# A change to a kernel

A Trainium2 kernel in Tile for eight cores. Each change is traced through the code before it is run; then its result is given, and at the end why.

## The inputs

From the reference program:

~~~python
kernel_name = 'mk_flamingo_gated_d1_seqx_r2_437b8b'
~~~

The reference program's inputs, by name, type and shape, before any split over the cores:

~~~text
x: bfloat16 [8, 1024, 512]
ctx_768: bfloat16 [8, 1024, 384]
g_xattn: bfloat16 [1]
g_ffn: bfloat16 [1]
L0_xattn_Wq: bfloat16 [512, 512]
L0_xattn_Wk: bfloat16 [384, 512]
L0_xattn_Wv: bfloat16 [384, 512]
L0_xattn_Wo: bfloat16 [512, 512]
L0_xattn_bo: bfloat16 [512]
L0_ffn_Wq: bfloat16 [512, 512]
L0_ffn_bq: bfloat16 [512]
L0_ffn_Wk: bfloat16 [512, 512]
L0_ffn_bk: bfloat16 [512]
L0_ffn_Wv: bfloat16 [512, 512]
L0_ffn_bv: bfloat16 [512]
L0_ffn_Wp: bfloat16 [512, 512]
L0_ffn_bp: bfloat16 [512]
L0_ffn_Wr: bfloat16 [15, 512]
L0_ffn_br: bfloat16 [15]
L0_ffn_Ws: bfloat16 [2, 512]
L0_ffn_bs: bfloat16 [2]
L0_ffn_temperature: bfloat16 [16, 1, 1]
L0_ffn_query_embedding: bfloat16 [16, 1, 32]
~~~

## The kernel

This version passes the check below.

~~~python
from concourse import bass, mybir
from concourse.masks import make_identity
BF = mybir.dt.bfloat16
F32 = mybir.dt.float32
I32 = mybir.dt.int32
AF = mybir.ActivationFunctionType
ALU = mybir.AluOpType
AX = mybir.AxisListType
GROUPS = [list(range(8))]
LN_EPS = 1e-5
F_SHIFT = -28.0
def input_shard_spec():
    allc = ("core_a", "core_b", "hbm")
    return {"x": (allc, None, None), "ctx_768": (allc, None, None)}
def exact_path(tc, ins, out):
    nc = tc.nc
    V, S, T, G, SP = nc.vector, nc.scalar, nc.tensor, nc.gpsimd, nc.sync
    gd = nc.dram_tensor("gath_exact", [8, 128, 4096], BF)
    def bcast(ap, p=128):
        return ap.unsqueeze(0).to_broadcast([p] + list(ap.shape))
    with tc.sbuf_pool(name="ec", bufs=1) as ec, tc.sbuf_pool(name="ew", bufs=2) as ew, \
            tc.psum_pool(name="es", bufs=2) as es, tc.psum_pool(name="et", bufs=1) as et, \
            tc.psum_pool(name="em", bufs=2) as em:
        def load(nm, shape, src, tag=None):
            t = ec.tile(shape, BF, name=nm, tag=tag or nm)
            SP.dma_start(out=t[:], in_=src)
            return t
        def load_w(nm, a):
            return load("e_" + nm, [128, a, 512], ins[nm][:, :].rearrange("(a p) o -> p a o", p=128), tag=f"wl{a}")
        def load_b(nm, ap, n):
            return load("e_" + nm, [128, n], bcast(ap))
        x_sb = load("e_x", [128, 8, 512], ins["x"][0].rearrange("(t p) d -> p t d", p=128))
        c_sb = load("e_c", [128, 8, 384], ins["ctx_768"][0].rearrange("(t p) d -> p t d", p=128))
        ident = ec.tile([128, 128], BF, name="e_id")
        make_identity(nc, ident[:])
        nhalf = ec.tile([128, 16], F32, name="e_nh")
        V.memset(nhalf[:], -0.5)
        g2 = ec.tile([128, 2], BF, name="e_g2")
        SP.dma_start(out=g2[:, 0:1], in_=bcast(ins["g_xattn"][:]))
        SP.dma_start(out=g2[:, 1:2], in_=bcast(ins["g_ffn"][:]))
        tg = ec.tile([128, 2], F32, name="e_tg")
        S.activation(tg[:], g2[:], AF.Exp, scale=2.0)
        V.tensor_scalar(tg[:], tg[:], 1.0, None, op0=ALU.add)
        V.reciprocal(tg[:], tg[:])
        V.tensor_scalar(tg[:], tg[:], -2.0, 1.0, op0=ALU.mult, op1=ALU.add)
        tm = load_b("L0_ffn_temperature", ins["L0_ffn_temperature"][:, 0, 0], 16)
        sp = ec.tile([128, 16], F32, name="e_sp")
        V.scalar_tensor_tensor(sp[:], tm[:], -1.0, tm[:], op0=ALU.mult, op1=ALU.min)
        S.activation(sp[:], sp[:], AF.Exp)
        S.activation(sp[:], sp[:], AF.Ln, bias=1.0)
        V.scalar_tensor_tensor(sp[:], tm[:], 0.0, sp[:], op0=ALU.max, op1=ALU.add)
        V.tensor_scalar(sp[:], sp[:], 32.0 ** -0.5, None, op0=ALU.mult)
        def tpose(dst, srcs, p=128):
            pt = et.tile([128, 8, 128], BF, name="e_tp")
            for i, s in enumerate(srcs):
                T.transpose(pt[:, i, 0:p], s, ident[0:p, 0:p])
            V.tensor_copy(dst, pt[:, 0:len(srcs), 0:p])
        def rows_T(dst, src, n):
            for t in range(8):
                tpose(dst[:, :, t * 128:(t + 1) * 128], [src[:, t, i * 128:(i + 1) * 128] for i in range(n)])
        def norm_T(dst, src):
            for t in range(8):
                st = ew.tile([128, 6], F32, name="e_st")
                mv = ew.tile([128, 2], F32, name="e_mv")
                V.bn_stats(st[:], src[:, t, :])
                V.bn_aggr(mv[:], st[:])
                rs = ew.tile([128, 1], F32, name="e_rs")
                G.tensor_scalar(rs[:], mv[:, 1:2], 1.0, LN_EPS, op0=ALU.mult, op1=ALU.add)
                G.tensor_tensor(rs[:], rs[:], nhalf[:, 0:1], op=ALU.pow)
                xn = ew.tile([128, 512], BF, name="e_xn")
                V.tensor_scalar(xn[:], src[:, t, :], mv[:, 0:1], rs[:], op0=ALU.subtract, op1=ALU.mult)
                tpose(dst[:, :, t * 128:(t + 1) * 128], [xn[:, i * 128:(i + 1) * 128] for i in range(4)])
        def cols(dst, w, n, src):
            for ct in range(4):
                for c in range(2):
                    p = em.tile([128, 512], F32, name="e_pj")
                    for i in range(n):
                        T.matmul(p[:], w[:, i, ct * 128:(ct + 1) * 128], src[:, i, c * 512:(c + 1) * 512],
                                 start=i == 0, stop=i == n - 1)
                    V.tensor_copy(dst[:, ct, c * 512:(c + 1) * 512], p[:])
        def rows(src, w, n, evac):
            for t in range(8):
                p = em.tile([128, 512], F32, name="e_pj")
                for i in range(n):
                    T.matmul(p[:], src[:, i, t * 128:(t + 1) * 128], w[:, i, :], start=i == 0, stop=i == n - 1)
                evac(t, p)
        def attend(dst, qT, kT, v, nh, hd, scale):
            for t in range(8):
                for h in range(nh):
                    r0, ct = (h * hd) % 128, (h * hd) // 128
                    s = es.tile([128, 1024], F32, name="e_s")
                    for c in range(2):
                        T.matmul(s[:, c * 512:(c + 1) * 512], qT[r0:r0 + hd, ct, t * 128:(t + 1) * 128],
                                 kT[r0:r0 + hd, ct, c * 512:(c + 1) * 512], start=True, stop=True)
                    nb = ew.tile([128, 1], F32, name="e_nb")
                    V.tensor_reduce(nb[:], s[:], axis=AX.X, op=ALU.max)
                    V.tensor_scalar(nb[:], nb[:], -scale, None, op0=ALU.mult)
                    p = ew.tile([128, 1024], BF, name="e_p")
                    sm = ew.tile([128, 1], F32, name="e_sm")
                    S.activation(p[:], s[:], AF.Exp, bias=nb[:], scale=scale, accum_out=sm[:])
                    V.reciprocal(sm[:], sm[:])
                    pT = ew.tile([128, 8, 128], BF, name="e_pT")
                    tpose(pT[:], [p[:, k * 128:(k + 1) * 128] for k in range(8)])
                    o = em.tile([128, 512], F32, name="e_pj")
                    for k in range(8):
                        T.matmul(o[:, 0:hd], pT[:, k, :], v[:, k, h * hd:(h + 1) * hd], start=k == 0, stop=k == 7)
                    V.tensor_scalar(dst[:, t, h * hd:(h + 1) * hd], o[:, 0:hd], sm[:], None, op0=ALU.mult)
        cT = ec.tile([128, 3, 1024], BF, name="e_cT")
        xT = ec.tile([128, 4, 1024], BF, name="e_xT")
        qT = ec.tile([128, 4, 1024], BF, name="e_qT")
        kT = ec.tile([128, 4, 1024], BF, name="e_kT")
        v = ec.tile([128, 8, 512], BF, name="e_v")
        o = ec.tile([128, 8, 512], BF, name="e_o")
        x2 = ec.tile([128, 8, 512], F32, name="e_x2")
        rows_T(cT, c_sb, 3)
        norm_T(xT, x_sb)
        cols(qT, load_w("L0_xattn_Wq", 4), 4, xT)
        cols(kT, load_w("L0_xattn_Wk", 3), 3, cT)
        rows(cT, load_w("L0_xattn_Wv", 3), 3, lambda t, p: V.tensor_copy(v[:, t, :], p[:]))
        attend(o, qT, kT, v, 8, 64, 64 ** -0.5)
        rows_T(xT, o, 4)
        bo = load_b("L0_xattn_bo", ins["L0_xattn_bo"][:], 512)
        def add_x(t, p):
            V.tensor_tensor(x2[:, t, :], p[:], bo[:], op=ALU.add)
            V.scalar_tensor_tensor(x2[:, t, :], x2[:, t, :], tg[:, 0:1], x_sb[:, t, :], op0=ALU.mult, op1=ALU.add)
        rows(xT, load_w("L0_xattn_Wo", 4), 4, add_x)
        norm_T(xT, x2)
        def load_wT(nm):
            w = load_w(nm, 4)
            wT = ec.tile([128, 4, 512], BF, name="e_wT", tag="wT")
            for it in range(4):
                tpose(wT[:, it, :].rearrange("p (a o) -> p a o", a=4), [w[:, a, it * 128:(it + 1) * 128] for a in range(4)])
            return wT
        bias = {n: load_b(f"L0_ffn_{n}", ins[f"L0_ffn_{n}"][:], 512) for n in ("bq", "bk", "bv", "bp")}
        qe = load_b("L0_ffn_query_embedding", ins["L0_ffn_query_embedding"][:, 0, :].flatten(), 512)
        def heads(ap):
            return ap.rearrange("p (h d) -> p h d", d=32)
        def q_row(t, p):
            q = ew.tile([128, 512], F32, name="e_q")
            V.tensor_tensor(q[:], p[:], bias["bq"][:], op=ALU.add)
            sq = ew.tile([128, 512], F32, name="e_sq")
            V.tensor_tensor(sq[:], q[:], q[:], op=ALU.mult)
            n = ew.tile([128, 16], F32, name="e_n")
            V.tensor_reduce(n[:], heads(sq[:]), axis=AX.X, op=ALU.add)
            G.tensor_tensor(n[:], n[:], nhalf[:], op=ALU.pow)
            V.tensor_tensor(heads(q[:]), heads(q[:]), n[:].unsqueeze(2).to_broadcast([128, 16, 32]), op=ALU.mult)
            V.tensor_tensor(o[:, t, :], q[:], qe[:], op=ALU.add)
        rows(xT, load_wT("L0_ffn_Wq"), 4, q_row)
        rows_T(qT, o, 4)
        def k_row(t, p):
            q = ew.tile([128, 512], F32, name="e_q")
            V.tensor_tensor(q[:], p[:], bias["bk"][:], op=ALU.add)
            V.tensor_tensor(heads(o[:, t, :]), heads(q[:]), sp[:].unsqueeze(2).to_broadcast([128, 16, 32]), op=ALU.mult)
        rows(xT, load_wT("L0_ffn_Wk"), 4, k_row)
        rows_T(kT, o, 4)
        rows(xT, load_wT("L0_ffn_Wv"), 4, lambda t, p: V.tensor_tensor(v[:, t, :], p[:], bias["bv"][:], op=ALU.add))
        attend(o, qT, kT, v, 16, 32, 1.0)
        rows_T(xT, o, 4)
        wrs = ec.tile([17, 512], BF, name="e_wrs")
        SP.dma_start(out=wrs[0:15, :], in_=ins["L0_ffn_Wr"][:, :])
        SP.dma_start(out=wrs[15:17, :], in_=ins["L0_ffn_Ws"][:, :])
        brs = ec.tile([128, 17], BF, name="e_brs")
        SP.dma_start(out=brs[:, 0:15], in_=bcast(ins["L0_ffn_br"][:]))
        SP.dma_start(out=brs[:, 15:17], in_=bcast(ins["L0_ffn_bs"][:]))
        wrsT = ec.tile([128, 4, 17], BF, name="e_wrsT")
        tpose(wrsT[:], [wrs[:, i * 128:(i + 1) * 128] for i in range(4)], 17)
        g = ec.tile([128, 8], F32, name="e_g")
        def gate(t, p):
            l = ew.tile([128, 17], F32, name="e_l")
            V.tensor_tensor(l[:], p[:, 0:17], brs[:], op=ALU.add)
            m8 = ew.tile([128, 8], F32, name="e_m8")
            V.max(m8[:], l[:, 0:15])
            m2 = ew.tile([128, 1], F32, name="e_m2")
            V.tensor_reduce(m2[:], l[:, 15:17], axis=AX.X, op=ALU.max)
            e = ew.tile([128, 20], F32, name="e_e")
            V.tensor_scalar(e[:, 0:15], l[:, 0:15], m8[:, 0:1], None, op0=ALU.subtract)
            V.tensor_scalar(e[:, 15:18], m8[:, 0:3], m8[:, 0:1], None, op0=ALU.subtract)
            V.tensor_scalar(e[:, 18:20], l[:, 15:17], m2[:], None, op0=ALU.subtract)
            S.activation(e[:], e[:], AF.Exp)
            sm = ew.tile([128, 3], F32, name="e_s3")
            V.tensor_reduce(sm[:, 0:1], e[:, 0:15], axis=AX.X, op=ALU.add)
            V.tensor_reduce(sm[:, 1:2], e[:, 18:20], axis=AX.X, op=ALU.add)
            V.tensor_reduce(sm[:, 2:3], e[:, 15:18], axis=AX.X, op=ALU.add)
            V.reciprocal(sm[:, 0:2], sm[:, 0:2])
            sw = ew.tile([128, 2], F32, name="e_sw")
            V.tensor_scalar(sw[:], e[:, 18:20], sm[:, 1:2], None, op0=ALU.mult)
            a = ew.tile([128, 2], F32, name="e_a")
            V.tensor_tensor(a[:, 0:1], sm[:, 2:3], sm[:, 0:1], op=ALU.mult)
            V.scalar_tensor_tensor(a[:, 0:1], a[:, 0:1], 3.0, sw[:, 1:2], op0=ALU.mult, op1=ALU.mult)
            V.tensor_reduce(a[:, 1:2], sw[:], axis=AX.X, op=ALU.add)
            V.scalar_tensor_tensor(a[:, 0:1], a[:, 1:2], sw[:, 0:1], a[:, 0:1], op0=ALU.mult, op1=ALU.add)
            V.tensor_scalar(g[:, t:t + 1], a[:, 0:1], 2.0, None, op0=ALU.mult)
        for t in range(8):
            p = em.tile([128, 512], F32, name="e_pj")
            for i in range(4):
                T.matmul(p[:, 0:17], xT[:, i, t * 128:(t + 1) * 128], wrsT[:, i, :], start=i == 0, stop=i == 3)
            gate(t, p)
        def fin(t, p):
            q = ew.tile([128, 512], F32, name="e_q")
            V.scalar_tensor_tensor(q[:], p[:], g[:, t:t + 1], bias["bp"][:], op0=ALU.mult, op1=ALU.add)
            V.scalar_tensor_tensor(o[:, t, :], q[:], tg[:, 1:2], x2[:, t, :], op0=ALU.mult, op1=ALU.add)
        rows(xT, load_wT("L0_ffn_Wp"), 4, fin)
        with tc.collective(replica_groups=GROUPS, shared_outs=[gd[:, :, :]], sems=1) as cc:
            (recv,) = cc.sems
            inc = cc.remote_dma_broadcast_einops(gd[:, :, :], o[:].rearrange("p t c -> p (t c)"),
                                                 remote_sem=recv, repeat="R p f -> S R p f")
            cc.wait_inc(recv, inc, acquire=[gd[:, :, :]])
        for r in range(8):
            SP.dma_start(out=out[r, :, :].rearrange("(t p) d -> p t d", p=128),
                         in_=gd[r, :, :].rearrange("p (t d) -> p t d", d=512))
def kernel(tc, ins, outs):
    exact_path(tc, ins, outs[0])
~~~

## The check

Each version is built for the chip and then run in the instruction-level simulator with its race detector on. The run must end, and the outputs must be finite and agree with the reference within bounds. A version can fail by a data race, a semaphore race, a deadlock, NaN or inf, wrong values, a read of memory that it has not written, or a refusal by the build. The simulator fills memory that was never written with NaN and refuses most reads of bytes that still belong to an earlier tile. Tile gives a tile its slot at its first write; tiles of one tag take their slots in the order in which the code first writes them, while other ready work may be reordered; a deadlock over slots is found when the kernel is built. The race detector takes semaphore waits and drains, with what follows from them, as order. Queue order serves between TensorE's matmuls and transposes, except in the row-tile case below; on another engine it does not order a compute instruction's write after an earlier compute instruction's read, whatever the distance. It also counts as data races, when nothing orders them, two engines on one PSUM bank and 32-partition quadrant, reads included; two matmuls from different row tiles of one tiling mode into one bank and quadrant; and two Pool instructions in which different Q7 cores both read or both write the same 16 partitions, the cores being counted from each operand's start partition. A wait on an engine's compute instruction covers its earlier compute instructions. Most reads of SBUF or PSUM bytes last written under another tensor's name are refused, padding included.

## Change 1, to the kernel above

~~~diff
--- before.py
+++ after.py
@@ -9,6 +9,8 @@
 GROUPS = [list(range(8))]
 LN_EPS = 1e-5
 F_SHIFT = -28.0
+R_LO = 1e-30
+R_HI = 1e25
 def input_shard_spec():
     allc = ("core_a", "core_b", "hbm")
     return {"x": (allc, None, None), "ctx_768": (allc, None, None)}
@@ -209,4 +211,543 @@
             SP.dma_start(out=out[r, :, :].rearrange("(t p) d -> p t d", p=128),
                          in_=gd[r, :, :].rearrange("p (t d) -> p t d", d=512))
 def kernel(tc, ins, outs):
-    exact_path(tc, ins, outs[0])
+    nc = tc.nc
+    out = outs[0]
+    V, S, T, G, SP = nc.vector, nc.scalar, nc.tensor, nc.gpsimd, nc.sync
+    x_d = ins["x"][0]
+    c_d = ins["ctx_768"][0]
+    sizes = [2, 2, 2, 1, 1]
+    gath = [nc.dram_tensor(f"gath{i}", [8, 128, 512 * n], BF) for i, n in enumerate(sizes)]
+    from contextlib import ExitStack
+    with tc.sbuf_pool(name="fl", bufs=1) as fl:
+        bad = main_path(tc, ins, out, gath, fl)
+    with tc.If(bad != 0):
+        exact_path(tc, ins, out)
+def main_path(tc, ins, out, gath, fl):
+    nc = tc.nc
+    V, S, T, G, SP = nc.vector, nc.scalar, nc.tensor, nc.gpsimd, nc.sync
+    x_d = ins["x"][0]
+    c_d = ins["ctx_768"][0]
+    from contextlib import ExitStack
+    with ExitStack() as es:
+        cst = es.enter_context(tc.sbuf_pool(name="cst", bufs=1))
+        wk = es.enter_context(tc.sbuf_pool(name="wk", bufs=2))
+        pp = es.enter_context(tc.sbuf_pool(name="pp", bufs=10))
+        ps = es.enter_context(tc.psum_pool(name="ps", bufs=1))
+        ring = {"s": [0, 2], "av": [6, 4], "mm": [7, 5]}
+        turn = {"s": 0, "av": 0, "mm": 0}
+        def bank(kind, shape, dt):
+            r = ring[kind]
+            b = r[turn[kind] % len(r)]
+            turn[kind] += 1
+            n = "x".join(str(v) for v in shape[1:]) + ("b" if dt == BF else "")
+            nm = f"{kind}{b}_{n}"
+            return ps.tile(shape, dt, name=nm, tag=nm, offset=b * 2048)
+        x_sb = cst.tile([128, 8, 512], BF, name="x_sb")
+        x2 = cst.tile([128, 8, 512], F32, name="x2")
+        c_sb = cst.tile([128, 8, 384], BF, name="c_sb", tag="A")
+        cT = cst.tile([128, 3, 1024], BF, name="cT", tag="Y")
+        xnT = cst.tile([128, 4, 1024], BF, name="xnT")
+        wq = cst.tile([128, 4, 512], BF, name="wq", tag="B")
+        wkk = cst.tile([128, 3, 512], BF, name="wkk")
+        wv = cst.tile([128, 3, 512], BF, name="wv")
+        wo = cst.tile([128, 4, 512], BF, name="wo")
+        qT = cst.tile([128, 4, 1024], BF, name="qT")
+        kT = cst.tile([128, 4, 1024], BF, name="kT")
+        vx = cst.tile([128, 8, 8, 66], BF, name="vx")
+        fkT = cst.tile([128, 4, 1024], BF, name="fkT")
+        vf = cst.tile([128, 8, 16, 34], BF, name="vf")
+        wT = [cst.tile([128, 4, 512], BF, name=f"wT{i}") for i in range(4)]
+        wrsT = cst.tile([128, 4, 17], BF, name="wrsT")
+        wrs = cst.tile([17, 512], BF, name="wrs")
+        ident = cst.tile([128, 128], BF, name="ident")
+        ones = cst.tile([128, 128], BF, name="ones")
+        bo_b = cst.tile([128, 512], BF, name="bo_b")
+        bq_b = cst.tile([128, 512], BF, name="bq_b")
+        bv_b = cst.tile([128, 512], BF, name="bv_b")
+        bp_b = cst.tile([128, 512], BF, name="bp_b")
+        qe_b = cst.tile([128, 512], BF, name="qe_b")
+        brs_b = cst.tile([128, 17], BF, name="brs_b")
+        bk_c = cst.tile([128, 4], BF, name="bk_c")
+        bk_f = cst.tile([128, 4], F32, name="bk_f")
+        tm_c = cst.tile([128, 4], BF, name="tm_c")
+        spk = cst.tile([128, 4], F32, name="spk")
+        sp1 = cst.tile([128, 4], F32, name="sp1")
+        bps = cst.tile([128, 512], F32, name="bps")
+        bos = cst.tile([128, 512], F32, name="bos")
+        g2 = cst.tile([128, 2], BF, name="g2")
+        tg = cst.tile([128, 2], F32, name="tg")
+        nhalf = cst.tile([128, 4], F32, name="nhalf")
+        rr = cst.tile([128, 192], F32, name="rr")
+        rx = rr[:, 0:64].rearrange("p (c a q h) -> p c a q h", c=4, a=4, q=2)
+        rf = rr[:, 64:192].rearrange("p (c a q h) -> p c a q h", c=4, a=4, q=2)
+        def bcast(ap, p=128):
+            return ap.unsqueeze(0).to_broadcast([p] + list(ap.shape))
+        SP.dma_start(out=x_sb[:, 0, :], in_=x_d[0:128, :])
+        S.dma_start(out=x_sb[:, 1, :], in_=x_d[128:256, :])
+        with nc.allow_non_contiguous_dma(reason="tiny per-partition parameters"):
+            tv = ins["L0_ffn_temperature"][:, 0, 0].rearrange("(t g) -> g t", g=4)
+            for g in range(4):
+                G.dma_start(out=tm_c[g * 32:(g + 1) * 32, :], in_=tv[g:g + 1, :].to_broadcast([32, 4]))
+            G.dma_start(out=g2[:, 0:1], in_=bcast(ins["g_xattn"][:]))
+            G.dma_start(out=g2[:, 1:2], in_=bcast(ins["g_ffn"][:]))
+            G.dma_start(out=bk_c[:], in_=ins["L0_ffn_bk"][:].rearrange("(t p) -> p t", p=128))
+        SP.dma_start(out=c_sb[:, 0:4, :], in_=c_d[0:512, :].rearrange("(t p) c -> p t c", p=128))
+        S.dma_start(out=wkk[:], in_=ins["L0_xattn_Wk"][:, :].rearrange("(a p) o -> p a o", p=128))
+        SP.dma_start(out=wq[:], in_=ins["L0_xattn_Wq"][:, :].rearrange("(a p) o -> p a o", p=128))
+        S.dma_start(out=c_sb[:, 4:8, :], in_=c_d[512:1024, :].rearrange("(t p) c -> p t c", p=128))
+        SP.dma_start(out=wv[:], in_=ins["L0_xattn_Wv"][:, :].rearrange("(a p) o -> p a o", p=128))
+        SP.dma_start(out=x_sb[:, 2:4, :], in_=x_d[256:512, :].rearrange("(t p) c -> p t c", p=128))
+        SP.dma_start(out=x_sb[:, 4:8, :], in_=x_d[512:1024, :].rearrange("(t p) c -> p t c", p=128))
+        wraw = []
+        def load_raw(nm):
+            w = wk.tile([128, 4, 512], BF, name="wraw", bufs=3)
+            SP.dma_start(out=w[:], in_=ins[nm][:, :].rearrange("(a p) i -> p a i", p=128))
+            wraw.append(w)
+        load_raw("L0_ffn_Wk")
+        SP.dma_start(out=wo[:], in_=ins["L0_xattn_Wo"][:, :].rearrange("(a p) o -> p a o", p=128))
+        SP.dma_start(out=bo_b[:], in_=bcast(ins["L0_xattn_bo"][:]))
+        SP.dma_start(out=bp_b[:], in_=bcast(ins["L0_ffn_bp"][:]))
+        for nm in ("L0_ffn_Wq", "L0_ffn_Wv", "L0_ffn_Wp"):
+            load_raw(nm)
+        SP.dma_start(out=bq_b[:], in_=bcast(ins["L0_ffn_bq"][:]))
+        SP.dma_start(out=qe_b[:], in_=bcast(ins["L0_ffn_query_embedding"][:, 0, :].flatten()))
+        SP.dma_start(out=bv_b[:], in_=bcast(ins["L0_ffn_bv"][:]))
+        SP.dma_start(out=wrs[0:15, :], in_=ins["L0_ffn_Wr"][:, :])
+        SP.dma_start(out=wrs[15:17, :], in_=ins["L0_ffn_Ws"][:, :])
+        SP.dma_start(out=brs_b[:, 0:15], in_=bcast(ins["L0_ffn_br"][:]))
+        SP.dma_start(out=brs_b[:, 15:17], in_=bcast(ins["L0_ffn_bs"][:]))
+        make_identity(nc, ident[:])
+        V.memset(nhalf[:], -0.5)
+        V.memset(ones[:], 1.0)
+        G.memset(vx[:, :, :, 64:65], 1.0)
+        G.memset(vf[:, :, :, 32:33], 1.0)
+        def transpose4(dst, srcs, eng=None):
+            n = len(srcs)
+            p = bank("mm", [128, 4, 128], BF)
+            for i, s in enumerate(srcs):
+                T.transpose(p[:, i, :], s, ident[:])
+            if eng is S:
+                S.copy(dst, p[:, 0:n, :])
+            else:
+                V.tensor_copy(dst, p[:, 0:n, :])
+        xn = {}
+        def ln_rows(src, key):
+            st = wk.tile([128, 6], F32, name="st", bufs=4)
+            mv = wk.tile([128, 2], F32, name="mv", bufs=4)
+            rs = wk.tile([128, 1], F32, name="rs", bufs=4)
+            V.bn_stats(st[:], src)
+            V.bn_aggr(mv[:], st[:])
+            G.tensor_scalar(rs[:], mv[:, 1:2], 1.0, LN_EPS, op0=ALU.mult, op1=ALU.add)
+            G.tensor_tensor(rs[:], rs[:], nhalf[:, 0:1], op=ALU.pow)
+            xn[key] = wk.tile([128, 512], BF, name="xn", bufs=4)
+            V.tensor_scalar(xn[key][:], src, mv[:, 0:1], rs[:], op0=ALU.subtract, op1=ALU.mult)
+        def ln_T(dst, t, key, eng=None):
+            v = xn.pop(key)
+            transpose4(dst[:, :, t * 128:(t + 1) * 128], [v[:, i * 128:(i + 1) * 128] for i in range(4)], eng)
+        def x_ln(t):
+            ln_rows(x_sb[:, t, :], ("x", t))
+            G.tensor_tensor(x2[:, t, :], x_sb[:, t, :], bos[:], op=ALU.add)
+        def x_lnT(t):
+            ln_T(xnT, t, ("x", t))
+        def ctx_tile(t, eng=None):
+            transpose4(cT[:, :, t * 128:(t + 1) * 128], [c_sb[:, t, i * 128:(i + 1) * 128] for i in range(3)], eng)
+        def x_q(cp, c, eng=None):
+            p = bank("mm", [128, 2, 256], F32)
+            for j in range(2):
+                ct = 2 * cp + j
+                for i in range(4):
+                    T.matmul(p[:, j, :], wq[:, i, ct * 128:(ct + 1) * 128], xnT[:, i, c * 256:(c + 1) * 256],
+                             start=i == 0, stop=i == 3, skip_group_check=True)
+            (S.copy if eng is S else V.tensor_copy)(qT[:, 2 * cp:2 * cp + 2, c * 256:(c + 1) * 256], p[:])
+        def x_k(ct, c, eng=None):
+            p = bank("mm", [128, 512], F32)
+            for i in range(3):
+                T.matmul(p[:], wkk[:, i, ct * 128:(ct + 1) * 128], cT[:, i, c * 512:(c + 1) * 512],
+                         start=i == 0, stop=i == 2)
+            (S.copy if eng is S else V.tensor_copy)(kT[:, ct, c * 512:(c + 1) * 512], p[:])
+        def x_v(t):
+            p = bank("mm", [128, 512], F32)
+            for i in range(3):
+                T.matmul(p[:], cT[:, i, t * 128:(t + 1) * 128], wv[:, i, :], start=i == 0, stop=i == 2)
+            V.tensor_copy(vx[:, t, :, 0:64], p[:].rearrange("p (h d) -> p h d", d=64))
+        def w_transpose(wi, it):
+            transpose4(wT[wi][:, it, :].rearrange("p (a o) -> p a o", a=4),
+                       [wraw[(0, 2, 1, 3)[wi]][:, ot, it * 128:(it + 1) * 128] for ot in range(4)])
+        def wrs_transpose():
+            p = bank("mm", [128, 4, 18], BF)
+            for i in range(4):
+                T.transpose(p[:, i, 0:17], wrs[:, i * 128:(i + 1) * 128], ident[0:17, 0:17])
+            V.tensor_copy(wrsT[:], p[:, :, 0:17])
+        P = {}
+        acc = {}
+        osb = {}
+        def x_s(c, pr, kp):
+            s = bank("s", [128, 2, 2, 256], F32)
+            for k in range(2):
+                for j in range(2):
+                    kt = 2 * kp + k
+                    T.matmul(s[:, j, k, :], kT[64 * j:64 * j + 64, pr, kt * 128:(kt + 1) * 128],
+                             qT[64 * j:64 * j + 64, pr, c * 256:(c + 1) * 256],
+                             start=True, stop=True, skip_group_check=True)
+            p = pp.tile([128, 2, 2, 256], BF, name="p")
+            S.activation(p[:], s[:], AF.Exp, scale=64 ** -0.5)
+            P[("x", c, pr, kp)] = p
+        def x_av(c, pr, kp):
+            p = P.pop(("x", c, pr, kp))
+            if kp == 0:
+                acc["x"] = bank("av", [128, 2, 2, 65], F32)
+                if pr == 0:
+                    osb[("x", c)] = wk.tile([128, 2, 512], BF, name="osx")
+            a = acc["x"]
+            for k in range(2):
+                for j in range(2):
+                    for q in range(2):
+                        T.matmul(a[:, q, j, :], p[:, j, k, q * 128:(q + 1) * 128], vx[:, 2 * kp + k, 2 * pr + j, 0:65],
+                                 start=kp == 0 and k == 0 and j == 0 and q == 0, stop=kp == 3 and k == 1,
+                                 skip_group_check=True)
+            if kp == 3:
+                r = rx[:, c, pr]
+                V.reciprocal(r, a[:, :, :, 64])
+                V.tensor_tensor(osb[("x", c)][:, :, pr * 128:(pr + 1) * 128].rearrange("p q (h d) -> p q h d", d=64),
+                                a[:, :, :, 0:64], r.unsqueeze(3).to_broadcast([128, 2, 2, 64]), op=ALU.mult)
+        def f_s(c, Q, kp):
+            ss = [bank("s", [128, 2, 2, 256], F32) for _ in range(2)]
+            for k in range(2):
+                for j in range(4):
+                    kt = 2 * kp + k
+                    T.matmul(ss[j // 2][:, j % 2, k, :], fkT[32 * j:32 * j + 32, Q, kt * 128:(kt + 1) * 128],
+                             late["fqT"][32 * j:32 * j + 32, Q, c * 256:(c + 1) * 256],
+                             start=True, stop=True, skip_group_check=True, tile_position=(32 * j, 0))
+            for u in range(2):
+                p = pp.tile([128, 2, 2, 256], BF, name="p")
+                S.activation(p[:], ss[u][:], AF.Exp, bias=F_SHIFT)
+                P[("f", c, Q, kp, u)] = p
+        def f_av(c, Q, kp, u, first, last, mode):
+            p = P.pop(("f", c, Q, kp, u))
+            if first and u == 0:
+                acc["f"] = bank("av", [128, 2, 4, 33], F32)
+                if Q == 0 and kp == 0:
+                    if c == 0:
+                        late["part"] = cst.tile([128, 4, 264], F32, name="part", tag="B")
+                    osb[("f", c)] = wk.tile([128, 2, 512], BF, name="osf")
+            a = acc["f"]
+            for k in range(2):
+                for j in range(2):
+                    for q in range(2):
+                        T.matmul(a[:, q, 2 * u + j, :], p[:, j, k, q * 128:(q + 1) * 128],
+                                 vf[:, 2 * kp + k, 4 * Q + 2 * u + j, 0:33],
+                                 start=first and u == 0 and k == 0 and j == 0 and q == 0,
+                                 stop=last and k == 1, skip_group_check=True)
+            if last and u == 1:
+                pv = late["part"][:, Q].rearrange("p (q h d) -> p q h d", q=2, h=4)
+                if mode == "save":
+                    V.tensor_copy(pv, a[:])
+                    return
+                src = a[:]
+                if mode == "add":
+                    V.tensor_tensor(pv, pv, a[:], op=ALU.add)
+                    src = pv
+                r = rf[:, c, Q]
+                V.reciprocal(r, src[:, :, :, 32])
+                V.tensor_tensor(osb[("f", c)][:, :, Q * 128:(Q + 1) * 128].rearrange("p q (h d) -> p q h d", d=32),
+                                src[:, :, :, 0:32], r.unsqueeze(3).to_broadcast([128, 2, 4, 32]), op=ALU.mult)
+        oT = {}
+        late = {}
+        def xp1(t):
+            o = osb[("x", t // 2)]
+            oT[t] = wk.tile([128, 4, 128], BF, name="oT", bufs=3)
+            transpose4(oT[t][:], [o[:, t % 2, i * 128:(i + 1) * 128] for i in range(4)])
+        def xp2(t):
+            p = bank("mm", [128, 512], F32)
+            o = oT.pop(t)
+            for i in range(4):
+                T.matmul(p[:], o[:, i, :], wo[:, i, :], start=i == 0, stop=i == 3)
+            V.scalar_tensor_tensor(x2[:, t, :], p[:], tg[:, 0:1], x2[:, t, :], op0=ALU.mult, op1=ALU.add)
+            ln_rows(x2[:, t, :], ("y", t))
+            G.tensor_tensor(x2[:, t, :], x2[:, t, :], bps[:], op=ALU.add)
+        def xp3(t):
+            if t == 0:
+                late["ynT"] = cst.tile([128, 4, 1024], BF, name="ynT", tag="Y")
+            ln_T(late["ynT"], t, ("y", t))
+        def f_k(cp, c):
+            p = bank("mm", [128, 2, 256], F32)
+            for j in range(2):
+                ct = 2 * cp + j
+                for i in range(4):
+                    T.matmul(p[:, j, :], wT[0][:, i, ct * 128:(ct + 1) * 128], late["ynT"][:, i, c * 256:(c + 1) * 256],
+                             start=i == 0, stop=i == 3, skip_group_check=True)
+            for j in range(2):
+                ct = 2 * cp + j
+                V.tensor_scalar(fkT[:, ct, c * 256:(c + 1) * 256], p[:, j, :], bk_f[:, ct:ct + 1], spk[:, ct:ct + 1],
+                                op0=ALU.add, op1=ALU.mult)
+        def f_v(t):
+            p = bank("mm", [128, 512], F32)
+            for i in range(4):
+                T.matmul(p[:], late["ynT"][:, i, t * 128:(t + 1) * 128], wT[1][:, i, :], start=i == 0, stop=i == 3)
+            V.tensor_tensor(vf[:, t, :, 0:32], p[:].rearrange("p (h d) -> p h d", d=32),
+                            bv_b[:].rearrange("p (h d) -> p h d", d=32), op=ALU.add)
+        qrow = {}
+        def f_q1(t):
+            c, i = t // 2, t % 2
+            if i == 0:
+                qrow[c] = [wk.tile([128, 2, 512], F32, name="qr"), wk.tile([128, 32], F32, name="qs")]
+            qr, qs = qrow[c]
+            p = bank("mm", [128, 512], F32)
+            for k in range(4):
+                T.matmul(p[:], late["ynT"][:, k, t * 128:(t + 1) * 128], wT[2][:, k, :], start=k == 0, stop=k == 3)
+            V.tensor_tensor(qr[:, i, :], p[:], bq_b[:], op=ALU.add)
+            sq = wk.tile([128, 512], F32, name="sq")
+            G.tensor_tensor(sq[:], qr[:, i, :], qr[:, i, :], op=ALU.mult)
+            V.tensor_reduce(qs[:, i * 16:(i + 1) * 16], sq[:].rearrange("p (h d) -> p h d", d=32), axis=AX.X, op=ALU.add)
+        def f_q2(c):
+            qr, a = qrow[c]
+            y = wk.tile([128, 32], F32, name="qy")
+            u = wk.tile([128, 32], F32, name="qu")
+            h = wk.tile([128, 32], F32, name="qh")
+            V.tensor_scalar(u[:].bitcast(I32), a[:].bitcast(I32), 1, None, op0=ALU.logical_shift_right)
+            V.tensor_scalar(y[:].bitcast(I32), u[:].bitcast(I32), -1.0, float(0x5F3759DF), op0=ALU.mult, op1=ALU.add)
+            V.tensor_scalar(h[:], a[:], -0.5, None, op0=ALU.mult)
+            for _ in range(3):
+                V.tensor_tensor(u[:], y[:], y[:], op=ALU.mult)
+                V.tensor_tensor(u[:], u[:], h[:], op=ALU.mult)
+                V.scalar_tensor_tensor(y[:], u[:], 1.5, y[:], op0=ALU.add, op1=ALU.mult)
+            for i in range(2):
+                m = wk.tile([128, 512], F32, name="sq")
+                G.tensor_tensor(m[:].rearrange("p (h d) -> p h d", d=32), qr[:, i, :].rearrange("p (h d) -> p h d", d=32),
+                                y[:, i * 16:(i + 1) * 16].unsqueeze(2).to_broadcast([128, 16, 32]), op=ALU.mult)
+                qb = wk.tile([128, 512], BF, name="qb", bufs=4)
+                G.tensor_tensor(qb[:], m[:], qe_b[:], op=ALU.add)
+                qrow[(c, i)] = qb
+        def f_q3(t):
+            qb = qrow.pop((t // 2, t % 2))
+            if t == 0:
+                late["fqT"] = cst.tile([128, 4, 1024], BF, name="fqT", tag="A")
+            transpose4(late["fqT"][:, :, t * 128:(t + 1) * 128], [qb[:, k * 128:(k + 1) * 128] for k in range(4)])
+        hT = {}
+        def fp0(c, Q):
+            if Q == 0:
+                hT[c] = wk.tile([128, 2, 4, 128], BF, name="hT")
+            p = bank("mm", [128, 4, 128], BF)
+            for i in range(2):
+                T.transpose(p[:, i, :], osb[("f", c)][:, i, Q * 128:(Q + 1) * 128], ident[:])
+            V.tensor_copy(hT[c][:, :, Q, :], p[:, 0:2, :])
+        gt = {}
+        def fp1(c):
+            lg = bank("mm", [128, 2, 17], F32)
+            for i in range(2):
+                for k in range(4):
+                    T.matmul(lg[:, i, :], hT[c][:, i, k, :], wrsT[:, k, :], start=i == 0 and k == 0, stop=k == 3,
+                             skip_group_check=True)
+            n = 2
+            ls = wk.tile([128, n, 17], F32, name="ls")
+            V.tensor_tensor(ls[:], lg[:], brs_b[:].unsqueeze(1).to_broadcast([128, n, 17]), op=ALU.add)
+            e = wk.tile([128, n, 20], F32, name="e")
+            m8 = wk.tile([128, n, 8], F32, name="m8")
+            m2 = wk.tile([128, n], F32, name="m2")
+            for i in range(n):
+                V.max(m8[:, i, :], ls[:, i, 0:15])
+            V.tensor_tensor(m2[:], ls[:, :, 15], ls[:, :, 16], op=ALU.max)
+            V.tensor_tensor(e[:, :, 0:15], ls[:, :, 0:15], m8[:, :, 0:1].to_broadcast([128, n, 15]), op=ALU.subtract)
+            V.tensor_tensor(e[:, :, 15:18], m8[:, :, 0:3], m8[:, :, 0:1].to_broadcast([128, n, 3]), op=ALU.subtract)
+            V.tensor_tensor(e[:, :, 18:20], ls[:, :, 15:17], m2[:].unsqueeze(2).to_broadcast([128, n, 2]), op=ALU.subtract)
+            gt[c] = e
+        def fp2(c):
+            n = 2
+            e = gt[c]
+            S.activation(e[:], e[:], AF.Exp)
+            sm = wk.tile([128, n, 3], F32, name="sm")
+            V.tensor_reduce(sm[:, :, 0], e[:, :, 0:15], axis=AX.X, op=ALU.add)
+            V.tensor_reduce(sm[:, :, 1], e[:, :, 18:20], axis=AX.X, op=ALU.add)
+            V.tensor_reduce(sm[:, :, 2], e[:, :, 15:18], axis=AX.X, op=ALU.add)
+            rc = wk.tile([128, n, 2], F32, name="rc")
+            V.reciprocal(rc[:], sm[:, :, 0:2])
+            sw = wk.tile([128, n, 2], F32, name="sw")
+            V.tensor_tensor(sw[:], e[:, :, 18:20], rc[:, :, 1:2].to_broadcast([128, n, 2]), op=ALU.mult)
+            g = wk.tile([128, n], F32, name="g")
+            gs = wk.tile([128, n], F32, name="gs")
+            V.tensor_tensor(g[:], sm[:, :, 2], rc[:, :, 0], op=ALU.mult)
+            V.tensor_tensor(gs[:], sw[:, :, 0], sw[:, :, 1], op=ALU.add)
+            V.scalar_tensor_tensor(g[:], g[:], 3.0, sw[:, :, 1], op0=ALU.mult, op1=ALU.mult)
+            V.tensor_tensor(gs[:], gs[:], sw[:, :, 0], op=ALU.mult)
+            V.tensor_tensor(g[:], g[:], gs[:], op=ALU.add)
+            V.tensor_scalar(g[:], g[:], 2.0, tg[:, 1:2], op0=ALU.mult, op1=ALU.mult)
+            gt[c] = g
+            gt[("res", c)] = wk.tile([128, 2, 512], BF, name="res")
+        def fp3(c, i):
+            p = bank("mm", [128, 512], F32)
+            for k in range(4):
+                T.matmul(p[:], hT[c][:, i, k, :], wT[3][:, k, :], start=k == 0, stop=k == 3)
+            V.scalar_tensor_tensor(gt[("res", c)][:, i, :], p[:], gt[c][:, i:i + 1], x2[:, 2 * c + i, :],
+                                   op0=ALU.mult, op1=ALU.add)
+        def send(gi, c, lo, hi):
+            gd = gath[gi]
+            with tc.collective(replica_groups=GROUPS, shared_outs=[gd[:, :, :]], sems=1) as cc:
+                (recv,) = cc.sems
+                inc = cc.remote_dma_broadcast_einops(
+                    gd[:, :, :], gt[("res", c)][:, lo:hi, :].rearrange("p t c -> p (t c)"),
+                    remote_sem=recv, repeat="R p f -> S R p f")
+                cc.wait_inc(recv, inc, acquire=[gd[:, :, :]])
+            r0 = (2 * c + lo) * 128
+            for r in range(0, 8, 2):
+                for t in range(hi - lo):
+                    eng = SP if (r // 2) % 2 == 0 else G
+                    eng.dma_start(
+                        out=out[r:r + 2, r0 + t * 128:r0 + (t + 1) * 128, :].rearrange("r p d -> p r d"),
+                        in_=gd[r:r + 2, :, t * 512:(t + 1) * 512].rearrange("r p d -> p r d"))
+        cnt = fl.tile([128, 3], F32, name="cnt")
+        cntb = fl.tile([128, 1], BF, name="cntb")
+        okm = fl.tile([128, 192], F32, name="okm")
+        flag = fl.tile([128, 1], I32, name="flag")
+        flags = fl.tile([128, 8, 1], I32, name="flags")
+        fsum = fl.tile([128, 1], I32, name="fsum")
+        def in_range(lo, hi, k):
+            V.tensor_scalar(okm[:, lo:hi], rr[:, lo:hi], R_LO, None, op0=ALU.is_ge)
+            V.scalar_tensor_tensor(okm[:, lo:hi], rr[:, lo:hi], R_HI, okm[:, lo:hi], op0=ALU.is_le, op1=ALU.mult)
+            V.tensor_reduce(cnt[:, k:k + 1], okm[:, lo:hi], axis=AX.X, op=ALU.add)
+        def share_flag():
+            V.tensor_tensor(cntb[:], cnt[:, 0:1], cnt[:, 1:2], op=ALU.add)
+            p = bank("mm", [128, 1], F32)
+            T.matmul(p[:], ones[:], cntb[:], start=True, stop=True)
+            V.tensor_scalar(flag[:], p[:], float(128 * 192) - 0.5, None, op0=ALU.is_lt)
+            with tc.collective(replica_groups=GROUPS, shared_outs=[flags[:]], sems=1) as cc:
+                (recv,) = cc.sems
+                inc = cc.remote_dma_broadcast_einops(flags[:], flag[:], remote_sem=recv, repeat="R p f -> S p R f")
+                cc.wait_inc(recv, inc, acquire=[flags[:]])
+            V.tensor_reduce(fsum[:], flags[:, :, 0], axis=AX.X, op=ALU.max)
+        def params():
+            V.scalar_tensor_tensor(sp1[:], tm_c[:], -1.0, tm_c[:], op0=ALU.mult, op1=ALU.min)
+            S.activation(sp1[:], sp1[:], AF.Exp)
+            S.activation(sp1[:], sp1[:], AF.Ln, bias=1.0)
+            S.activation(tg[:], g2[:], AF.Exp, scale=2.0)
+            V.scalar_tensor_tensor(spk[:], tm_c[:], 0.0, sp1[:], op0=ALU.max, op1=ALU.add)
+            V.tensor_scalar(spk[:], spk[:], 32.0 ** -0.5, None, op0=ALU.mult)
+            V.tensor_copy(bk_f[:], bk_c[:])
+            V.tensor_scalar(tg[:], tg[:], 1.0, None, op0=ALU.add)
+            V.reciprocal(tg[:], tg[:])
+            V.tensor_scalar(tg[:], tg[:], -2.0, 1.0, op0=ALU.mult, op1=ALU.add)
+        def scaled_biases():
+            V.tensor_scalar(bos[:], bo_b[:], tg[:, 0:1], None, op0=ALU.mult)
+            V.tensor_scalar(bps[:], bp_b[:], tg[:, 1:2], None, op0=ALU.mult)
+        EP = mybir.EngineType
+        with tc.manual_schedule(engines={EP.PE, EP.Activation}):
+            ln_rows(x_sb[:, 0, :], ("x", 0))
+            ln_rows(x_sb[:, 1, :], ("x", 1))
+            params()
+            for t in range(4):
+                ctx_tile(t, S)
+            x_lnT(0)
+            x_lnT(1)
+            x_k(0, 0, S)
+            x_q(0, 0)
+            xs = [(c, pr, kp) for c in range(4) for pr in range(4) for kp in range(4)]
+            fs = [(0, Q, kp) for Q in range(4) for kp in range(2)]
+            fs += [(0, Q, kp) for Q in range(4) for kp in range(2, 4)]
+            fs += [(c, Q, kp) for c in range(1, 4) for Q in range(4) for kp in range(4)]
+            bgx, bgf = {}, {}
+            def at(i, fn, *a):
+                bgx.setdefault(i, []).append((fn, a))
+            def af(i, fn, *a):
+                bgf.setdefault(i, []).append((fn, a))
+            at(0, ctx_tile, 4); at(0, ctx_tile, 5); at(0, ctx_tile, 6); at(0, ctx_tile, 7); at(0, x_k, 0, 1)
+            at(1, x_k, 1, 0); at(2, x_v, 0); at(2, x_v, 1); at(3, x_k, 1, 1); at(3, x_q, 1, 0)
+            at(4, x_v, 2); at(4, x_v, 3); at(5, x_k, 2, 0); at(5, x_v, 4); at(6, x_v, 5); at(6, x_k, 2, 1)
+            at(7, x_v, 6); at(7, x_v, 7); at(8, x_k, 3, 0); at(9, x_k, 3, 1)
+            at(7, scaled_biases)
+            at(8, x_ln, 2); at(9, x_ln, 3); at(11, x_lnT, 2); at(11, x_lnT, 3)
+            at(12, x_q, 0, 1); at(14, x_q, 1, 1)
+            for t in range(2):
+                at(12 + t, lambda t=t: G.tensor_tensor(x2[:, t, :], x_sb[:, t, :], bos[:], op=ALU.add))
+            for j in range(4):
+                at(16 + 2 * j, x_ln, 4 + j); at(18 + 2 * j, x_lnT, 4 + j)
+            at(26, x_q, 0, 2); at(27, x_q, 1, 2)
+            at(28, x_q, 0, 3); at(29, x_q, 1, 3)
+            for it in range(4):
+                at(12 + it, w_transpose, 0, it)
+                at(22 + it, w_transpose, 2, it)
+                at(36 + it, w_transpose, 1, it)
+                at(44 + it, w_transpose, 3, it)
+            at(48, wrs_transpose)
+            for c in range(3):
+                b = 16 * c + 20
+                for i in range(2):
+                    t = 2 * c + i
+                    at(b + 2 * i, xp1, t); at(b + 1 + 2 * i, xp2, t); at(b + 4 + 2 * i, xp3, t)
+                at(b + 8, f_k, 0, c); at(b + 9, f_k, 1, c)
+            for i in range(2):
+                at(32 + i, f_q1, i)
+                at(44 + i, f_q3, i)
+            at(35, f_q2, 0)
+            for t in range(4):
+                at(50 + 2 * t, f_v, t)
+            for i in range(2):
+                t = 6 + i
+                af(i, xp1, t); af(i, xp2, t); af(2 + i, xp3, t)
+            af(4, f_k, 0, 3); af(5, f_k, 1, 3)
+            for t in range(4, 8):
+                af(t + 2, f_v, t)
+            for c in range(1, 4):
+                b = {1: 6, 2: 20, 3: 34}[c]
+                if c == 1:
+                    b = 10 - 4
+                for i in range(2):
+                    af(b + i, f_q1, 2 * c + i)
+                    af(b + 6 + i, f_q3, 2 * c + i)
+                af(b + 3, f_q2, c)
+            for c in range(3):
+                b = 16 * (c + 1) + 3
+                af(b, fp1, c); af(b + 2, fp2, c)
+                af(b + 3, fp3, c, 0); af(b + 4, fp3, c, 1)
+                af(b + 5, send, c, c, 0, 2)
+            af(60, in_range, 0, 64 + 96, 0)
+            pend = []
+            def do_av(st):
+                if st[0] == "x":
+                    x_av(*st[1:])
+                    return
+                c, Q, kp, u = st[1:]
+                if c == 0:
+                    f_av(c, Q, kp, u, kp % 2 == 0, kp % 2 == 1, "save" if kp < 2 else "add")
+                else:
+                    f_av(c, Q, kp, u, kp == 0, kp == 3, "plain")
+            x_s(*xs[0])
+            for i, st in enumerate(xs):
+                if i + 1 < len(xs):
+                    x_s(*xs[i + 1])
+                pend.append(("x",) + st)
+                if len(pend) > 1 and i >= 5:
+                    do_av(pend.pop(0))
+                if len(pend) > 1 and i >= 8:
+                    do_av(pend.pop(0))
+                for fn, a in bgx.get(i, []):
+                    fn(*a)
+            while pend:
+                do_av(pend.pop(0))
+            ring.update(s=[0, 2, 4], av=[6], mm=[7])
+            f_s(*fs[0])
+            for i, st in enumerate(fs):
+                if i + 1 < len(fs):
+                    f_s(*fs[i + 1])
+                for u in range(2):
+                    pend.append(("f",) + st + (u,))
+                if len(pend) > 2:
+                    for u in range(2):
+                        do_av(pend.pop(0))
+                    pc, pQ, pk = fs[i - 1]
+                    if pk == 3:
+                        bgf.setdefault(i + 1, []).append((fp0, (pc, pQ)))
+                for fn, a in bgf.get(i, []):
+                    fn(*a)
+            ring.update(mm=[7, 0, 1, 2, 3])
+            while pend:
+                do_av(pend.pop(0))
+            fp0(3, 3)
+            fp1(3)
+            in_range(160, 192, 1)
+            share_flag()
+            fp2(3)
+            for i in range(2):
+                fp3(3, i)
+                send(3 + i, 3, i, i + 1)
+        bad = nc.values_load(fsum[0:1, 0:1], min_val=0, max_val=1)
+    return bad
~~~

### Trace

1. Hunks in order.
   - Hunk 1 adds `R_LO`, `R_HI`.
   - Hunk 2 makes `kernel` call `main_path` and then, under `tc.If(bad != 0)`, the old `exact_path`.
   - `main_path` adds pools `cst`, `wk`, `pp` and `ps` (`fl` is opened in `kernel` and passed in), PSUM tiles at fixed offsets through `bank`, shared tags A, B and Y, tables `bgx` and `bgf`, five result broadcasts, and one flag broadcast into SBUF `flags`.

2. SBUF space, padded to 32 B.
   - `cst`: x_sb 8192, x2 16384, A 8192, Y 8192, xnT 8192, B 4224 gives 53376. wkk, wv, wo bring 63616; qT and kT 80000; vx 8448, fkT 8192, vf 8704 give 105344; four wT 121728. The small tables, biases and rr end at 133728.
   - `wk`: wraw 12288, st/mv/rs 384, xn 4096, osx and osf 8192, oT 3072, qr 8192, qs 256, sq 4096, qy/qu/qh 768, qb 4096, hT 4096, gate tiles 1152, res 4096, which is 54784.
   - `pp` is 20480 and `fl` 928. The total is 209920 against about 212,800. It fits with about 2,900 to spare.

3. PSUM banks in the x phase. `s` tiles are 4 KiB at banks 0-1 and 2-3; av uses 6 and 4; mm uses 7 and 5. Do row tiles collide? `s[:, j, k, :]` has a j stride of 2048 B, so the 64-row tile j=0 fills one bank and j=1 the next. Both k of one j share a row tile. No collision.

4. PSUM banks in the f phase: `s=[0, 2, 4]`, `av=[6]`, `mm=[7]`. `ss[j // 2][:, j % 2, k, :]` gives each of the four 32-row tiles its own bank. With turn at 64, the first call takes bases 2 and 4, the next 0 and 2. Base 2 passes from row tiles 0/1 to 2/3, but the `S.activation` read lies between, so reuse waits on it. Base 4 covers the old av4 and mm5; those tiles end in Vector or Scalar reads, and the overlap is left to Tile's address tracking.

5. Accumulation flags. `x_av` starts only at kp=0, k=0, j=0, q=0, so the other three regions find clear bits and overwrite, as the Trainium skill's PSUM page describes for one `first_mm` per bank. `a` is 1040 B, one bank. `f_av` starts at u=0 and u=1 follows; `a` is 1056 B. In `x_q` and `f_k`, the j=0 group is finished before j=1 clears the bits, and data survives. `fp1` starts once at i=0, k=0. All sound.

6. x phase order, by hand.
   - xs[2] (kt 4,5) is issued at i=1; `x_k(0, 1)` ran in bgx[0] after context tiles 4 to 7. xs[8] issues at i=7 after `x_k(2, 0)` at 5 and `x_q(1, 0)` at 3. xs[16] issues at 15 after `x_q(0, 1)` at 12 and `x_lnT` at 11. xs[32] issues at 31 after 26.
   - av: first pop at i=5 needs vx 0,1 (written at 2); i=7 needs 4,5 (5 and 6); i=8 needs 6,7 (7). The lag shrinks to one by i=12. xs[15] is consumed at 16, before `xp1(0)` at 20.
   - `pp` holds at most about 7 of 10 tiles.

7. f phase order.
   - fs[8] kp=2 needs `f_k(., 2)`, done at bgx 60 and 61. fs[9] kp=3 issues at i=8 after af 4, 5. Its av at i=10 needs vf 6,7, written at 8 and 9.
   - fqT for c=1 is needed at i=15 and written at 12, 13; c=2 at 31 against 26, 27; c=3 at 47 against 40, 41.
   - fs[15] is consumed at i=16, `fp0(0, 3)` runs at 17, `fp1(0)` at 19. c=2: fp0 at 49, fp1 at 51. fs[63] drains after the loop, before `fp0(3, 3)`.

8. Shared tags and slots. Could a shared tag be overwritten early or block? B: `wq` is last read at 29, `part` first written in the f phase. A: `c_sb` last read at 0, `fqT` written at 44. Y: `cT` last read at 9, `ynT` written at 24. `wraw` has three slots and four loads; the fourth waits for `w_transpose(0, it)` at 12 to 15, which needs only the first load and the early DMAs. Params loaded behind it on SP (`bq_b` and later) are first needed at 32. `xn` with four slots holds at most three around i=23. No cycle appears.

9. Never-written bytes. `vx` column 64 and `vf` column 32 come from `G.memset`; columns 65 and 33 are not read. `transpose4` copies only `0:n`; `fp0` copies `0:2`. `wrs_transpose` writes 17 of 18 columns: the odd last half-word pads into column 17, unread, and 36 B steps keep words aligned. `cnt` column 2 is unwritten and unread. Each `rr` entry is written before `in_range`: 0:160 is rx plus c 0 to 2, ready by i=48 against af 60; 160:192 is c=3.

10. Arithmetic.
   - `f_q2`: the shift is on an I32 view; `-1*u + 0x5F3759DF` rounds in fp32 by tens of bits, harmless to a seed refined three times by `(u + 1.5) * y`.
   - Residuals: `x2 = x + tg0*bo + tg0*p`, then `+ tg1*bp`, then `p * (2*tg1*gate)`, equal to the old formulas. Head and temperature indexing `(t g) -> g t` matches 4 heads per 128 columns.
   - wT order `(0, 2, 1, 3)` gives Wk, Wv, Wq, Wp as used.
   - Without a maximum, the shift of -28 makes a sum of 1024 terms about 7e-10 for scores near 0; its reciprocal of about 1.4e9 lies below 1e25.

11. Flag. 192 is exact in BF16; the ones matmul gives 24576, and `is_lt` 24575.5 gives 0. `flags` lives in `fl`, used for nothing else while remote writes can land, and `cc.wait_inc(..., acquire=[flags[:]])` precedes the reduce. `bad` is a register when `fl` closes. If 0, `exact_path` is skipped; if 1, it rewrites `out`, and all cores agree on the maximum.

12. Sends. `res` has two slots; c=2 reuses c=0's after its broadcast at 24. gath[3] and gath[4] carry one tile each, with r0 768 and 896. Pool compute operands all start at partition 0, so its cores keep their partitions.

13. Legality. GpSimd never touches PSUM; each Vector op has at most one PSUM tensor input; ScalarE takes an immediate bias such as `F_SHIFT` per the skill's activation page. Whether the builder accepts `bias=F_SHIFT`, or a collective inside `tc.If`, is not shown in these lines.

14. Weighing: no fault followed to an end. The riskiest access is the four-row-tile score write into banks 4-5 and rotated bases, closed by the `S.activation(p[:], ss[u][:], ...)` read between uses. Remaining doubt is the about 2,900 B of space and builder acceptance. The forecast is a pass.

Verdict before the run: it passes the check (chance of passing: 75 in 100).

### Result

The version passed the check.

## Why change 1 passed

A near version read memory that it had not written, or went out of bounds:

~~~text
concourse.bass_interp.WorkerFailure: Worker process crashed during simulation: 1 (exit code 1), 2 (exit code 1), 3 (exit code 1), 4 (exit code 1), 5 (exit code 1), 6 (exit code 1), 7 (exit code 1), 8 (exit code 1)
Worker 1 raised RuntimeError: Attempt to read data for sbuf tensor kT_119 (id: 16) accessed memory that's uninitialized
(The other workers' errors are in this exception's `raised`, and on stderr.)
~~~

From that version to this one:

~~~diff
--- before.py
+++ after.py
@@ -650,10 +650,8 @@
             def af(i, fn, *a):
                 bgf.setdefault(i, []).append((fn, a))
-            for j in range(4):
-                at(0, ctx_tile, 4 + j)
-            at(1, x_k, 0, 1); at(1, x_v, 0); at(2, x_v, 1); at(2, x_v, 2); at(2, x_v, 3)
-            at(3, x_k, 1, 0); at(3, x_v, 4); at(4, x_v, 5); at(4, x_k, 1, 1); at(5, x_v, 6); at(5, x_v, 7)
-            at(5, x_q, 1, 0); at(6, x_k, 2, 0); at(7, x_k, 2, 1)
-            at(9, x_k, 3, 0); at(10, x_k, 3, 1)
+            at(0, ctx_tile, 4); at(0, ctx_tile, 5); at(0, ctx_tile, 6); at(0, ctx_tile, 7); at(0, x_k, 0, 1)
+            at(1, x_k, 1, 0); at(2, x_v, 0); at(2, x_v, 1); at(3, x_k, 1, 1); at(3, x_q, 1, 0)
+            at(4, x_v, 2); at(4, x_v, 3); at(5, x_k, 2, 0); at(5, x_v, 4); at(6, x_v, 5); at(6, x_k, 2, 1)
+            at(7, x_v, 6); at(7, x_v, 7); at(8, x_k, 3, 0); at(9, x_k, 3, 1)
             at(7, scaled_biases)
             at(8, x_ln, 2); at(9, x_ln, 3); at(11, x_lnT, 2); at(11, x_lnT, 3)
@@ -718,5 +716,7 @@
                     x_s(*xs[i + 1])
                 pend.append(("x",) + st)
-                if len(pend) > 1:
+                if len(pend) > 1 and i >= 5:
+                    do_av(pend.pop(0))
+                if len(pend) > 1 and i >= 8:
                     do_av(pend.pop(0))
                 for fn, a in bgx.get(i, []):
~~~

The tightest place is the score matmul for kp=2 in the first head pair. Trip i of the x loop calls `x_s(*xs[i + 1])` before it runs `bgx[i]`. So trip 1 issues xs[2], which reads kT tile 0 at columns 512 to 767, and only `x_k(0, 1)` writes those. `at(0, x_k, 0, 1)` puts that write in trip 0, after context tiles 4 to 7.

The near version had `at(1, x_k, 0, 1)`, coded after that read, so the read had no earlier producer. Its message names `kT_119` as uninitialised; xs[2] is the first kT read coded ahead of its write. More reads there also come too early:
- `at(3, x_k, 1, 0)` follows xs[4], also issued in trip 3.
- With `if len(pend) > 1:` alone, `x_av` ran at i=1, before `at(1, x_v, 0)` and `at(2, x_v, 1)`; its calls at i=2, 3 and 4 likewise came before the last vx tiles they read, written at 2, 4 and 5.

Now `x_k(1, 0)` sits at 1, and `i >= 5` holds the first `x_av` until the vx tiles written at trip 2 exist. At i=8 it needs vx 6 and 7, written at 7.

The rule, that a read coded ahead of the first write of its bytes finds unwritten memory, comes from the code's order, the stated check and the message.

The trace in hindsight. The forecast was right. Step 6 decided it: "xs[2] (kt 4,5) is issued at i=1; `x_k(0, 1)` ran in bgx[0]" is the exact order the near version broke, and its `x_av` counts cover vx as well. No step's conclusion is false; step 10's "tens of bits" should read tens of units of the integer pattern. The space sum of 209920 recounts, leaving about 2,900 B. Step 6 left out xs[4], xs[6], xs[10], xs[12] and xs[14]; their `x_k` writes at 1, 3, 6, 8 and 9 precede issue at 3, 5, 9, 11 and 13. Step 4 left the overlap at base 4 to Tile's tracking, and step 13 left open builder acceptance of `bias=F_SHIFT` and of a collective inside `tc.If`; the pass settles the overlap for the build and simulator, and the acceptance for the build. A run on the chip is not run.

To carry over. When a software-pipelined loop issues the next trip's reads before the current trip's background work, check that each producer is scheduled at least one trip before the trip that issues its reader, for the score operands and the delayed value operands alike.
